# A change to a kernel

A Trainium2 kernel in raw Bass. Each change is traced through the code before it is run; then its result is given, and at the end why.

## The inputs

The reference program's inputs, by name, type and shape:

~~~text
x: float32 [1250, 512]
src: int32 [40000]
dst: int32 [40000]
edge_weight: float32 [40000]
L0_gnn_W_self: float32 [512, 512]
L0_gnn_W_neigh: float32 [512, 512]
L0_gnn_bias: float32 [512]
L0_gnn_gamma: float32 [512]
L0_gnn_beta: float32 [512]
L0_mix_Wq: float32 [512, 512]
L0_mix_bq: float32 [512]
L0_mix_Wk: float32 [512, 512]
L0_mix_bk: float32 [512]
L0_mix_Wv: float32 [512, 512]
L0_mix_bv: float32 [512]
L0_mix_Wo: float32 [512, 512]
L0_mix_bo: float32 [512]
L0_mix_W1: float32 [512, 256]
L0_mix_b1: float32 [256]
L0_mix_W2: float32 [256, 512]
L0_mix_b2: float32 [512]
L0_mix_g1: float32 [512]
L0_mix_be1: float32 [512]
L0_mix_g2: float32 [512]
L0_mix_be2: float32 [512]
L0_ffn_Wg: float32 [512, 16]
L0_ffn_bg: float32 [16]
L0_ffn_We: float32 [16, 512, 512]
L0_ffn_be: float32 [16, 512]
L1_gnn_W_conv: float32 [512, 128]
L1_gnn_b_conv: float32 [128]
L1_gnn_W_lin: float32 [128, 512]
L1_gnn_b_lin: float32 [512]
L1_mix_Wq: float32 [512, 512]
L1_mix_bq: float32 [512]
L1_mix_Wk: float32 [512, 512]
L1_mix_bk: float32 [512]
L1_mix_Wv: float32 [512, 512]
L1_mix_bv: float32 [512]
L1_mix_Wo: float32 [512, 512]
L1_mix_bo: float32 [512]
L1_mix_temperature: float32 [1]
L1_ffn_ln_g: float32 [512]
L1_ffn_ln_b: float32 [512]
L1_ffn_w_r: float32 [8, 512]
L1_ffn_b_r: float32 [8]
L1_ffn_W1: float32 [8, 512, 2048]
L1_ffn_b1: float32 [8, 2048]
L1_ffn_W2: float32 [8, 2048, 512]
L1_ffn_b2: float32 [8, 512]
~~~

## The kernel

This version passes the check below. Parts that the changes do not touch are left out, as marked.

~~~python
import math
from contextlib import ExitStack, contextmanager
import concourse.bass as bass
from concourse import mybir
ALU = mybir.AluOpType
ACT = mybir.ActivationFunctionType
F32 = mybir.dt.float32
F32R = mybir.dt.float32r
I32 = mybir.dt.int32
U32 = mybir.dt.uint32
BF16 = mybir.dt.bfloat16
AX_X = mybir.AxisListType.X
P = 128
D = 512
KD = D // P
NODES = 1250
NT = 125
T = NODES // NT
# ... lines 19 to 23 left out
BUCKET = 32
NB = -(-NODES // BUCKET)
# ... lines 26 to 28 left out
CHUNKS = GROUP // P
SLOTS_PER_P = NG * CHUNKS
ONE_HOT = T * BUCKET
DST = NB * BUCKET
SECTION = 40
# ... lines 34 to 36 left out
BANK = SECTION // BANKS
EXPERTS_0 = 16
EXPERTS = 8
DFF = 2048
GCN = 128
# ... lines 42 to 45 left out
        self.before, self.done, self.round, self.per_round = 0, 0, None, 0
# ... lines 47 to 55 left out
    def link(self, instruction):
        self.step(instruction)
        self.settle()
    @contextmanager
    def rounds(self, n, per_round):
        self.before, self.done = self.before + self.done, 0
# ... lines 62 to 65 left out
        self.before, self.done, self.round = self.before + n * per_round, 0, None
def staggered(steps, per_round, first, second, third, n=T, ways=2):
# ... lines 68 to 96 left out
def tile(a, t):
    return a[0:NT, t, :] if isinstance(t, int) else a[0:NT, bass.ds(t, 1), :].squeeze(1)
def column(a, t):
    return a[0:NT, t:t + 1] if isinstance(t, int) else a[0:NT, bass.ds(t, 1)]
# ... lines 101 to 104 left out
class Memory:
# ... lines 106 to 109 left out
    def sb(self, name, shape, dtype=F32):
        return self.stack.enter_context(self.nc.sbuf_tensor(self.prefix + name, shape, dtype))
    def psum(self, name, shape, dtype=F32):
        return self.stack.enter_context(self.nc.psum_tensor(self.prefix + name, shape, dtype))
# ... lines 114 to 123 left out
class Norm:
    def __init__(self, m, name):
        self.stats = m.sb(name + "_stats", [P, T, 6])
        self.mean, self.diff, self.var, self.std, self.rstd = (
            m.sb(f"{name}_{n}", [P, T]) for n in ("mean", "diff", "var", "std", "rstd"))
# ... lines 129 to 138 left out
    def variance(self, nc, steps, t=None):
        v = nc.vector
        mean, diff, var, std, rstd = (a[0:NT, :] if t is None else column(a, t)
# ... lines 142 to 164 left out
class Positions:
# ... lines 166 to 172 left out
        for buffer in (work[:].rearrange("p u d -> p (u d)"), work2[:].rearrange("p u d -> p (u d)"),
                       turned[:].rearrange("p u k n -> p (u k n)")):
# ... lines 175 to 180 left out
        self.before, self.ones = m.sb("before_h", [P, P], BF16), m.sb("ones_h", [P, P], BF16)
# ... lines 182 to 186 left out
        self.groups, self.groups_i, self.first, self.last = (
            m.sb("groups", [NB, 1]), m.sb("groups_i", [NB, 1], I32), m.sb("first", [NB, 1]), m.sb("last", [NB, 1]))
# ... lines 189 to 196 left out
    def section(self, a, n, j):
        at = n * SECTION + j * BANK
# ... lines 199 to 259 left out
    def bases(self, nc, dve, c, g):
# ... lines 261 to 274 left out
        v.tensor_tensor(self.base_h[:, 0, :], self.base, self.base_h[:, 1, :], ALU.subtract).then_inc(s["base_made"], 1)
# ... lines 276 to 278 left out
        v.tensor_copy(g.group_offset[0:1, :], self.table).then_inc(s["taken"], 2)
# ... lines 280 to 285 left out
    def ranks(self, nc, dve, c, g):
        s, v, r = self.s, nc.vector, slice(0, NT)
        for n in range(SECTIONS):
            at = slice(n * SECTION, (n + 1) * SECTION)
# ... lines 290 to 295 left out
            v.reduce_sum(rank.rearrange("p (j e) -> p j e", j=BANKS), self.chosen[r].rearrange("p j b e -> p j e b"),
                         AX_X).then_inc(s["taken"], 1)
            dve.wait_ge(s["taken"], n + 3)
# ... lines 299 to 305 left out
    def count(self, pe, g):
# ... lines 307 to 317 left out
        for n in range(SECTIONS):
            pe.wait_ge(s["taken"], n + 1 if n > 1 else 2)
# ... lines 320 to 327 left out
        self.x, self.xn = None, m.sb("xn_rows", [P, T, D])
        self.ones, self.ident = m.sb("ones", [P, P]), m.sb("ident", [P, P])
        self.before, self.iota = m.sb("before", [P, P]), m.sb("iota", [P, ONE_HOT])
# ... lines 331 to 344 left out
def load_matrix(sp, buffer, matrix, arrived):
    sp.dma_start(buffer[:], matrix.rearrange("(k p) n -> p k n", p=P)).then_inc(arrived, 16)
def load_row(sp, buffer, vector, arrived):
    sp.dma_start(buffer[:], vector.partition_broadcast(P)).then_inc(arrived, 16)
class Cut:
    def __init__(self, arena):
        self.arena, self.used = arena, 0
    def take(self, *shape):
        size = math.prod(shape)
        part = self.arena[:, self.used:self.used + size]
# ... lines 355 to 358 left out
            return part.rearrange("p (a b) -> p a b", a=shape[0])
        return part.rearrange("p (a b c) -> p a b c", a=shape[0], b=shape[1])
# ... lines 361 to 366 stand in the diff
        work, work2, wo, w1, w2, mixed_w = (cut.take(*shape) for shape in (
            (2, D), (2, D), (KD, D), (KD, 2 * P), (2, D), (KD, D)))
        kv_t, k_sum, q_sum, b2 = cut.take(KD, P), cut.take(D), cut.take(D), cut.take(D)
        assert cut.used <= 2 * T * DST
        w = {n: m.sb(n, [P, KD, D]) for n in ("Wq", "Wk", "Wv")}
        w["Wo"] = wo
        rows = {n: m.sb(n, [P, D]) for n in ("bq", "bk", "bv", "be1")}
        rows["b2"] = b2
        after = Cut(arena[:, 2 * T * DST + T * D:])
# ... lines 376 to 378 left out
        turned = m.sb("turned", [P, 2, KD, NT])
# ... lines 380 to 383 left out
        n1, n2, n3 = Norm(m, "n1"), Norm(m, "n2"), Norm(m, "n3")
        banks = m.psum("banks", [P, 8, D])
        ps_t = banks[:, 0:2, :]
# ... lines 387 to 400 left out
        def _(sp):
            positions.load(sp, A, g)
            for n in ("Wq", "Wk", "Wv"):
# ... lines 404 to 409 stand in the diff
            sp.dma_start(b1[:], A["L0_mix_b1"].rearrange("(k p) -> p k", p=P), allow_slow_non_contiguous=True).then_inc(s["weights"], 16)
            sp.wait_ge(positions.s["made"], 9)
            sp.dma_start(g.slot_rows.rearrange("(n p) d -> p n d", p=P),
# ... lines 413 to 419 stand in the diff
            sp.wait_ge(s["q_out"], T + 1)
            load_matrix(sp, w["Wq"], A["L0_gnn_W_neigh"], s["late_weights"])
            load_matrix(sp, w["Wk"], A["L0_gnn_W_self"], s["late_weights"])
            load_row(sp, rows["bq"], A["L0_gnn_bias"], s["late_weights"])
# ... lines 424 to 434 left out
        def _(dve):
# ... lines 436 to 443 left out
            n1.all_stats(nc, c, g.x)
            n1.variance(nc, c)
            with c.rounds(T // 2, 2) as j:
                for u in range(2):
                    t = j * 2 + u
                    c.step(n1.apply(nc, tile(g.xn, t), tile(g.x, t), t))
# ... lines 450 to 456 stand in the diff
                c.link(v.tensor_tensor(work[r, u, :], work[r, u, :], rows["g1"][r, :], ALU.mult))
                v.tensor_tensor(work[r, u, :], work[r, u, :], rows["be1"][r, :], ALU.add).then_inc(s["in_ready"], 1)
            def add_biases(t, u):
# ... lines 460 to 465 stand in the diff
            def dots(sink_to, source_to):
# ... lines 467 to 523 left out
            def attended(t, u):
                dve.wait_ge(s["d_done"], t + 3)
                c.link(v.tensor_tensor(work2[r, u, :], out(ps_b), rows["bo"][r, :], ALU.add))
                v.tensor_tensor(tile(v_, t), work2[r, u, :], tile(g.xn, t), ALU.add).then_inc(s["d_out"], 1)
# ... lines 528 to 537 left out
                c.link(v.tensor_tensor(work2[r, u, :], tile(v_, t), rows["b2"][r, :], ALU.add))
# ... lines 539 to 546 left out
        def _(act):
# ... lines 548 to 550 left out
            def copy_turned(done, ready, used, t, u):
                act.wait_ge(done, t + 3)
                act.wait_ge(used, t + 1)
                nc.scalar.copy(turned[:, u].rearrange("p k n -> p (k n)"), ps_t[:, u, 0:KD * NT]).then_inc(ready, 1)
            def evacuate(t, u):
                copy_turned(s["turned_out"], s["turned_ready"], s["v_done"], t, u)
# ... lines 557 to 562 left out
            def side(t):
# ... lines 564 to 566 left out
                nc.scalar.copy(turned[:, u].rearrange("p k n -> p (k n)"), ps_t[:, u, 0:KD * NT]).then_inc(s["side_ready"], 1)
                if t >= 2:
                    act.wait_ge(s[f"side_stored{u}"], 32 * (t // 2))
                for i, ps in enumerate((ps_a, ps_b)):
                    act.wait_ge(s["side_done"], 2 * t + i + 1)
                    nc.scalar.copy(side_out[0:NT, 2 * u + i, :], ps[0:NT, :]).then_inc(s["side_copied"], 1)
# ... lines 573 to 577 left out
            for i in range(KD):
                act.wait_ge(s["mix_done"], i + 1)
                nc.scalar.copy(mixed_w[:, i, :], (ps_b, ps_c)[i % 2]).then_inc(s["mix_out"], 1)
# ... lines 581 to 584 left out
            def gelu(t, u):
                act.wait_ge(s["h_done"], t + 3)
                act.wait_ge(s["f_done"], t + 1)
                nc.scalar.activation(hidden[:, u, 0, :], ps_a[:, 0:NT], ACT.Gelu, bias=b1[:, 0:1]).then_inc(s["h_ready"], 1)
                nc.scalar.activation(hidden[:, u, 1, :], ps_b[:, 0:NT], ACT.Gelu, bias=b1[:, 1:2]).then_inc(s["h_ready"], 1)
# ... lines 590 to 593 left out
        def _(pe):
            for n in ("turned_out", "v_done", "scaled_used", "w_used", "d_turned", "d_done", "f_turned", "h_done", "f_done"):
                pe.sem_inc(s[n], 2)
            pe.sem_inc(s["q_out"], 1)
            pe.sem_inc(s["k_out"], 1)
            pe.sem_inc(s["v_out"], 1)
            pe.sem_inc(s["d_out"], 1)
# ... lines 601 to 607 stand in the diff
                def f(t, u):
                    pe.wait_ge(ready, t + 1)
                    for i in range(KD):
                        last = pe.transpose(ps_t[:, u, i * NT:(i + 1) * NT], source[0:NT, u, i * P:(i + 1) * P],
# ... lines 612 to 653 left out
            def add_scaled(t, u):
# ... lines 655 to 658 left out
                if is_tile(t, T - 1):
                    pe.wait_ge(s["scaled_used"], T + 2)
                    pe.sem_inc(s["sums2_done"], 1)
# ... lines 662 to 665 left out
            def products(t, u):
# ... lines 667 to 673 left out
                if is_tile(t, T - 1):
                    pe.wait_ge(s["w_used"], T + 2)
                    pe.sem_inc(s["kv_done"], 1)
# ... lines 677 to 690 left out
            def ff_up(t, u):
                pe.wait_ge(s["f_ready"], t + 1)
                pe.wait_ge(s["h_ready"], t * 2 + 2)
# ... lines 694 to 698 left out
            def ff_down(t, u):
                pe.wait_ge(s["h_ready"], t * 2 + 4)
# ... lines 701 to 703 left out
                last.then_inc(s["f_done"], 1)
            staggered(b, 0, turn(s["f_in"], s["f_turned"], work), ff_up, ff_down)
# ... lines 706 to 712 stand in the diff
        m = Memory(nc, stack, "ad_")
        edges = m.sb("edges", [P, SLOTS_PER_P, 4])
        to = m.sb("to", [P, BUFS, CHUNKS, ONE_HOT], F32R)
        row, row_high, row_low = (m.sb(n, [P, BUFS, CHUNKS, P], F32R) for n in ("row", "row_high", "row_low"))
        ps = m.psum("ps", [P, BUFS, 2, 512])
        ps_w, ps_c = ps[:, :, 0, :], ps[:, :, 1, :]
        totals = arena[:, 0:2 * T * DST].rearrange("p (m b n) -> p m b n", m=2, b=T)
        weights = totals[:, 0]
        loaded, columns_made, rows_made, scaled, low_scaled, used, added, chain, arrived = (m.sem(n) for n in (
# ... lines 722 to 732 left out
        @block.sync
        def _(sp):
# ... lines 735 to 741 stand in the diff
            def build_rows(t, u):
                pool.wait_ge(used, t + 1)
                for c in range(pool_rows(t)):
                    last = nc.gpsimd.tensor_scalar(row[:, u, c, :], g.iota[:, 0:P], field(t, c, 0), None, ALU.is_equal)
                last.then_inc(rows_made, 1)
            def scale_low(t, u):
                pool.wait_ge(columns_made, t + 1)
                nc.gpsimd.tensor_tensor(row_low[:, u, CHUNKS - POOL_LOW:], row[:, u, CHUNKS - POOL_LOW:].bitcast(F32),
# ... lines 750 to 752 left out
        def _(dve):
# ... lines 754 to 762 left out
            def add(t, u):
                at = dve.value_load(g.group_offset[0:1, t:t + 1] if isinstance(t, int)
# ... lines 765 to 777 left out
        def _(act):
            act.wait_ge(loaded, 16)
            def scale(t, u):
                act.wait_ge(rows_made, t + 1)
# ... lines 782 to 789 left out
        def _(pe):
            pe.sem_inc(used, BUFS)
            pe.sem_inc(added, BUFS)
            def product(t, u):
                pe.wait_ge(columns_made, t + 1)
                pe.wait_ge(added, t + 1)
                pe.wait_ge(rows_made, t + 1)
# ... lines 797 to 806 left out
FT = DFF // P
FC = DFF // D
HALF = KD * DFF
class Experts:
    def __init__(self, nc, A, stack, arena):
        m = Memory(nc, stack, "ex_")
        self.up, self.down = A["L1_ffn_W1"], A["L1_ffn_W2"]
# ... lines 814 to 819 stand in the diff
        up, down = (w[e] if isinstance(e, int) else w[bass.ds(e, 1)].squeeze(0) for w in (self.up, self.down))
        at = 2 * u * HALF
        sp.dma_start(self.weights[:, at:at + HALF].rearrange("p (k f) -> p k f", k=KD),
                     up.rearrange("(k p) f -> p k f", p=P)).then_inc(self.loaded[u, "up"], 16)
        sp.dma_start(self.weights[:, at + HALF:at + 2 * HALF].rearrange("p (f d) -> p f d", f=FT),
# ... lines 825 to 829 left out
    for constant in (3.0, 12.0, 768.0):
# ... lines 831 to 834 left out
class Scalars:
    def __init__(self, m, name):
        self.stats, self.both = m.sb(name + "_stats", [P, 2, 6]), m.sb(name + "_both", [P, T, 2])
        self.value, self.y, self.off = (m.sb(f"{name}_{n}", [P, 2]) for n in ("value", "y", "off"))
        self.half_i = m.sb(name + "_half_i", [P, 2], I32)
        self.roots, self.lift = m.sb(name + "_roots", [P, T, 2]), m.sb(name + "_lift", [P, T])
    def mean(self, t):
        return self.both[0:NT, t, 0:1]
    def rstd(self, t):
        return self.roots[0:NT, t, 0:1]
    def second(self, t):
        return self.roots[0:NT, t, 1:2]
# ... lines 847 to 849 left out
    def one_root(self, v, c, t):
        value, y, off, half_i = (a[0:NT, 0:1] for a in (self.value, self.y, self.off, self.half_i))
        c.link(v.tensor_scalar(value, self.both[0:NT, t, 1:2], LN_EPS, None, ALU.add))
# ... lines 853 to 860 stand in the diff
        self.one_root(v, c, t)
    def take_twice(self, v, c, x, t):
        self.moments(v, c, x, t)
        c.step(v.tensor_scalar(self.value[0:NT, 0:1], self.both[0:NT, t, 1:2], LN_EPS, None, ALU.add))
# ... lines 865 to 871 stand in the diff
MID = HALF_T * NT
TURNS = ([("gate_w", 0)] + [("gate", t) for t in range(T)] + [("b1", 0)] + [("ln", t) for t in range(T)]
         + [("agg", t) for t in range(T)] + [("value", 0), ("value", 1), ("value", 2)]
         + [turn for t in range(T) for turn in ((("value", t + 3), ("row", t)) if t + 3 < T else (("row", t),))])
TURN = {key: n for n, key in enumerate(TURNS)}
def scatter_rows(nc, g, choices):
    for i in choices:
        n, t = divmod(i, T)
# ... lines 880 to 885 stand in the diff
        def at(first, *shape):
            size = math.prod(shape)
            part = arena[:, first:first + size]
            if len(shape) == 2:
# ... lines 890 to 901 stand in the diff
        agg_t = sums[:, T * GCN:T * GCN + T * NT].rearrange("p (t n) -> p t n", t=T)
        past = sums[:, 800:800 + SLOT_TILES * EXPERTS].rearrange("p (s e) -> p s e", e=EXPERTS)
        marks = sums[:, 2 * DST - T * P:].rearrange("p (t n) -> p t n", t=T)
        before_tile = sums[:, 1100:1100 + (T + 1) * EXPERTS].rearrange("p (t e) -> p t e", e=EXPERTS)
# ... lines 906 to 917 stand in the diff
        b_conv, temperature = m.sb("b_conv", [P, 1]), m.sb("temperature", [P, 1])
        small = [m.sb(f"small{i}", [P, T, HEADS]) for i in range(8)]
        qk, q_sum, k_sum, sink, alloc, comp, scale, tmp = small
# ... lines 921 to 925 left out
        in_tiles, ends, first_slot = (m.sb(n, [P, EXPERTS]) for n in ("in_tiles", "ends", "first_slot"))
# ... lines 927 to 935 stand in the diff
                 "logits_done picked counted odds_in odds2_ready slots_ready marked first_turned "
# ... lines 937 to 940 left out
        def turn_bank(key):
            return banks[:, 4 + TURN[key] % 2, :]
        def y_bank(t):
            return banks[0:NT, (0, 7)[t % 2], :]
# ... lines 945 to 954 stand in the diff
            load_row(sp, temperature, A["L1_mix_temperature"], s["tail_in"])
            sp.dma_start(b_conv[:], A["L1_gnn_b_conv"].rearrange("(p a) -> p a", a=1)).then_inc(s["tail_in"], 16)
            sp.wait_ge(s["product_done"], T)
            for buffer, name in ((wq, "Wq"), (wk, "Wk"), (wv, "Wv")):
                load_matrix(sp, buffer, A["L1_mix_" + name], s["qkv_in"])
            load_matrix(sp, w_conv, A["L1_gnn_W_conv"], s["qkv_in"])
            for buffer, name in ((bq, "mix_bq"), (bk, "mix_bk"), (bv, "mix_bv"), (b_lin, "gnn_b_lin"), (bo, "mix_bo")):
                load_row(sp, buffer, A["L1_" + name], s["qkv_in"])
            sp.dma_start(w_lin, A["L1_gnn_W_lin"]).then_inc(s["qkv_in"], 16)
            sp.wait_ge(s["chosen"], 1)
            e = sp.value_load(best[0:1, 0:1], min_val=0, max_val=EXPERTS_0 - 1)
# ... lines 966 to 973 stand in the diff
            sp.wait_ge(s["out_done"], T)
            x.load(sp, 1, 1)
            sp.wait_ge(s["tail_in"], 16 * 5)
        @block.gpsimd
        def _(pool):
            total = in_sum[r, 0, MID:]
            for b in range(1, T):
                if b > 1:
# ... lines 982 to 990 stand in the diff
                    pool.wait_ge(s["weight_summed"], b - 1)
                nc.gpsimd.tensor_tensor(total, total if b > 1 else weights[r, 0, :], weights[r, b, :],
                                        ALU.add).then_inc(s["weight_summed"], 1)
            pool.wait_ge(s["row_ready"], 1)
            for t in range(T):
                pool.wait_ge(s["ln_ready"], t + 1)
                nc.gpsimd.tensor_tensor(tile(g.x, t), tile(g.x, t), normed[r, t % 2, :], ALU.add).then_inc(s["pooled"], 1)
                pool.wait_ge(s["pooled"], 2 * t + 1)
                nc.gpsimd.tensor_tensor(tile(g.x, t), tile(g.x, t), b_lin[r], ALU.add).then_inc(s["pooled"], 1)
# ... lines 1000 to 1002 left out
        def _(act):
            def evacuate(key, to, bank):
                n = TURN[key]
                act.wait_ge(s["turned_out"], n + 1)
                nc.scalar.copy(to, bank).then_inc(s["moved_out"], 1)
            evacuate(("gate_w", 0), gate_t, turn_bank(("gate_w", 0))[:, 0:KD * EXPERTS_0].rearrange("p (k e) -> p k e", k=KD))
            def ec_normal(t):
                act.wait_ge(s["ec_ready"], t + 1)
                if t >= 2:
                    act.wait_ge(s["turned_out"], TURN["gate", t - 2] + 1)
                nc.scalar.activation(normed[r, t % 2, :], tile(g.x, t), ACT.Identity, bias=column(n1.lift, t),
                                     scale=n1.rstd(t)).then_inc(s["ec_normed"], 1)
# ... lines 1015 to 1034 left out
            def agg_out(t):
                act.wait_ge(s["agg_done"], t + 1)
                if t >= 2:
# ... lines 1038 to 1043 stand in the diff
                    evacuate(("agg", t - 1), agg_t[:, t - 1, :], turn_bank(("agg", t - 1))[:, 0:NT])
            evacuate(("agg", T - 1), agg_t[:, T - 1, :], turn_bank(("agg", T - 1))[:, 0:NT])
            def value_out(t):
                if t >= 2:
                    act.wait_ge(s["out_done"], t - 1)
                evacuate(("value", t), turned[:, t % 2, :], turn_bank(("value", t))[:, 0:KD * NT])
# ... lines 1050 to 1060 stand in the diff
                lift(t)
                if t + 3 < T:
                    value_out(t + 3)
                row_out(t)
# ... lines 1065 to 1071 stand in the diff
            c = Steps(dve, s["chain"])
            v.reduce_sum(in_sum[r, 0, 0:MID], counts[r, :, 0:MID].rearrange("p b n -> p n b"), AX_X).then_inc(s["summed"], 1)
            def degrees_in(i):
                part = in_degree[r, i * HALF_T:(i + 1) * HALF_T]
                dve.wait_ge(s["degrees"], i + 1)
# ... lines 1077 to 1083 stand in the diff
                v.scalar_tensor_tensor(tile(g.x, t), banks[r, t % 3, :], column(in_degree, t), tile(g.x, t),
                                       ALU.mult, ALU.add).then_inc(s["taken"], 1)
# ... lines 1086 to 1092 stand in the diff
            def inverse_root():
                dve.wait_ge(s["weight_degrees"], 1)
                c.link(v.tensor_scalar(positive[r, :], banks[r, 6, 0:T], 0.0, None, ALU.is_gt))
                c.link(v.tensor_tensor(degree[r, :], banks[r, 6, 0:T], positive[r, :], ALU.mult))
                c.link(v.tensor_tensor(degree[r, :], degree[r, :], positive[r, :], ALU.subtract))
# ... lines 1098 to 1110 left out
            v.tensor_scalar(spread, g.ones[er, :], logit[:, 0:1], None, ALU.mult).then_inc(s["logits"], 1)
# ... lines 1112 to 1115 left out
            v.tensor_scalar(shifted[:], scores, top0[:, 0:1], None, ALU.subtract).then_inc(s["shifted_ready"], 1)
# ... lines 1117 to 1120 left out
            dve.wait_ge(s["tail_in"], 16 * 5)
            c.link(v.reciprocal(temperature[:], temperature[:]))
            dve.wait_ge(s["qkv_in"], 16 * 10)
# ... lines 1124 to 1126 left out
            v.tensor_tensor(b_lin, b_lin, banks[:, 6, :], ALU.add).then_inc(s["row_ready"], 1)
            dve.wait_ge(s["row_ready"], 1)
            dve.wait_ge(s["fetched"], 32)
            def after_expert(t):
# ... lines 1131 to 1135 left out
                if t >= 2:
                    dve.wait_ge(s["turned_out"], TURN["ln", t - 2] + 1)
                    dve.wait_ge(s["pooled"], 2 * t - 3)
                v.tensor_scalar(normed[r, t % 2, :], tile(g.x, t), n1.mean(t), n1.rstd(t), ALU.subtract,
                                ALU.mult).then_inc(s["ln_ready"], 1)
            def add_biases(t):
                for name, bank, bias, to in (("q", 1, bq, qw[r, t % 2, :]), ("k", 2, bk, kw[r, t % 2, :]),
                                             ("v", 3, bv, tile(g.xn, t))):
                    dve.wait_ge(s[name + "_done"], t + 1)
                    v.tensor_tensor(to, banks[r, bank, :], bias[r], ALU.add).then_inc(s[name + "_out"], 1)
                dve.wait_ge(s["conv_done"], t + 1)
                v.tensor_scalar(conv[r, t, :], banks[r, 6, 0:GCN], column(g.dinv, t), None, ALU.mult).then_inc(s["conv_out"], 1)
# ... lines 1148 to 1174 left out
            v.tensor_tensor(comp[r], comp[r], comp[r], ALU.subtract).then_inc(s["comp_in"], 1)
# ... lines 1176 to 1181 left out
            def value(t):
                if t >= 2:
                    dve.wait_ge(s["turned_out"], TURN["value", t - 2] + 1)
                v.tensor_tensor(heads(scaled[r, t % 2, :]), heads(tile(g.xn, t)), over_head(tile(scale, t)),
                                ALU.mult).then_inc(s["value_ready"], 1)
            def out(t):
                dve.wait_ge(s["out_done"], t + 1)
                dve.wait_ge(s["pooled"], 2 * t + 2)
                v.tensor_tensor(tile(g.x, t), tile(g.x, t), y_bank(t), ALU.add).then_inc(s["out_taken"], 1)
                dve.wait_ge(s["out_taken"], t + 1)
# ... lines 1192 to 1201 stand in the diff
            for t in range(T):
                out(t)
                if t + 3 < T:
                    value(t + 3)
# ... lines 1206 to 1220 left out
            v.tensor_tensor(odds[r, :], top[1][r, :], top[0][r, :], ALU.subtract).then_inc(s["odds_in"], 1)
# ... lines 1222 to 1241 left out
            for t in range(T):
                v.tensor_scalar(marks[r, t, :], g.iota[r, 0:P], column(least, t), None, ALU.is_equal).then_inc(s["marked"], 1)
# ... lines 1244 to 1269 left out
        def _(pe):
            def ring(key):
                n = TURN[key]
                if n >= 2:
                    pe.wait_ge(s["moved_out"], n - 1)
                return turn_bank(key)
            def arrived(key):
                pe.wait_ge(s["moved_out"], TURN[key] + 1)
            def turn_tile(key, rows):
# ... lines 1279 to 1281 left out
                last.then_inc(s["turned_out"], 1)
            def degrees(n, bank, tiles, done):
# ... lines 1284 to 1287 left out
            def product(t):
                if t >= 3:
                    pe.wait_ge(s["taken"], t - 2)
# ... lines 1291 to 1293 left out
                last.then_inc(s["product_done"], 1)
# ... lines 1295 to 1304 left out
            for t in range(T):
                product(t)
                if t == 1:
                    pe.wait_ge(s["summed"], 1)
                    degrees(0, 6, range(HALF_T), s["degrees"])
# ... lines 1310 to 1316 stand in the diff
                                            g.ident[0:EXPERTS_0, 0:EXPERTS_0])
                    last.then_inc(s["turned_out"], 1)
                if t == 6:
                    pe.wait_ge(s["weight_summed"], T - 1)
                    degrees(1, 6, range(T), s["weight_degrees"])
# ... lines 1322 to 1332 left out
            pe.wait_ge(s["tail_in"], 16 * 5)
            pe.transpose(ring(("b1", 0))[:, 0:P], b1_rows, g.ident[:]).then_inc(s["turned_out"], 1)
            pe.wait_ge(s["qkv_in"], 16 * 10)
            pe.wait_ge(s["spread_ready"], 1)
            pe.matmul(banks[:, 6, :], conv_spread, w_lin, start=True, stop=True).then_inc(s["row_done"], 1)
# ... lines 1338 to 1374 left out
            def gather_turn(t):
                pe.wait_ge(s["agg_out"], t + 1)
                pe.transpose(ring(("agg", t))[:, 0:NT], agg[r, t % 2, :], g.ident[r, r]).then_inc(s["turned_out"], 1)
# ... lines 1378 to 1385 left out
                turn_tile(("value", t), scaled[r, t % 2, :])
# ... lines 1387 to 1400 left out
            pe.wait_ge(s["rest_in"], 48)
# ... lines 1402 to 1406 left out
            for t in range(T):
# ... lines 1408 to 1411 left out
                pe.wait_ge(s["rows_made"], t + 1)
                turn_tile(("row", t), tile(g.xn, t))
# ... lines 1414 to 1419 left out
            pe.matmul(banks[r, 2, 0:half_n], g.before[r, r], picked, start=True, stop=True).then_inc(s["counted"], 1)
            pe.matmul(banks[:, 2, half_n:2 * half_n], g.ones[r, :], picked, start=True, stop=True).then_inc(s["counted"], 1)
# ... lines 1422 to 1428 left out
def expert_tiles(nc, A, g, x):
    with ExitStack() as stack:
        m = Memory(nc, stack, "et_")
        turned, hidden_t = x.turned, m.sb("hidden_t", [P, FT, P])
        rows_in, y = m.sb("rows_in", [P, D]), m.sb("y", [P, D])
        b2, marks = m.sb("b2", [P, EXPERTS, D]), m.sb("marks", [P, T, P])
        turned_marks = hidden_t[:].rearrange("p f n -> p (f n)")[:, 0:T * NT]
        ps_t, ps_y = m.psum("ps_t", [P, D]), m.psum("ps_y", [P, D])
# ... lines 1437 to 1456 left out
        def _(sp):
# ... lines 1458 to 1465 left out
            for t in range(T):
                sp.wait_ge(s["summed"], t + 1)
# ... lines 1468 to 1470 left out
        def _(pool):
            def announce(e):
                for part in ("up", "down"):
                    pool.wait_ge(x.loaded[e % 2, part], 16 * (e // 2 + 1))
                    pool.sem_inc(s["weights_ready"], 1)
# ... lines 1476 to 1483 left out
            pool.sem_inc(s["low_done"], 1)
# ... lines 1485 to 1489 left out
            for t in range(T):
# ... lines 1491 to 1494 left out
                nc.gpsimd.tensor_tensor(g.x[0:NT, t, :], g.x[0:NT, t, :], g.xn[0:NT, t, :], ALU.add).then_inc(s["low_added"], 1)
            pool.wait_ge(s["low_added"], T)
            pool.wait_ge(s["y_stored"], last_end(pool) * 16)
            pool.sem_inc(s["all_done"], 1)
# ... lines 1499 to 1503 left out
            for t in range(T):
                pool.wait_ge(g.gathered[t], 16)
                nc.gpsimd.tensor_scalar(g.xn[0:NT, t, :], g.xn[0:NT, t, :], g.gates[0:NT, 1, t:t + 1], None,
                                        ALU.mult).then_inc(s["high_scaled"], 1)
                pool.wait_ge(s["high_scaled"], t + 1)
                nc.gpsimd.tensor_tensor(g.x[0:NT, t, :], g.x[0:NT, t, :], g.xn[0:NT, t, :], ALU.add).then_inc(s["high_added"], 1)
            pool.wait_ge(s["high_added"], T)
        @block.vector
# ... lines 1512 to 1518 stand in the diff
                                        ALU.is_equal, ALU.mult).then_inc(s["marked"], 1)
            dve.wait_ge(s["b2_in"], 16)
            with used_tiles(dve) as t:
# ... lines 1522 to 1525 left out
                nc.vector.tensor_tensor(y[:], ps_y[:], b2[:, bass.ds(e, 1), :].squeeze(1), ALU.add).then_inc(s["y_out"], 1)
            for t in range(T):
                dve.wait_ge(s["high_added"], t + 1)
                dve.wait_ge(s["last_done"], t + 1)
                nc.vector.tensor_tensor(g.x[0:NT, t, :], g.x[0:NT, t, :], ps_last[0:NT, t % 4, :], ALU.add).then_inc(s["summed"], 1)
            dve.wait_ge(s["summed"], T)
        @block.scalar
        def _(act):
            def load_rows(t):
                act.dma_start(rows_in[:], in_rows[bass.ds(t, 1)].squeeze(0)).then_inc(s["rows_loaded"], 16)
# ... lines 1536 to 1550 left out
            for n, first in enumerate(range(0, T, KD)):
                act.wait_ge(s["marks_turned"], n + 1)
                size = min(KD, T - first) * NT
                nc.scalar.copy(turned_marks[:, first * NT:first * NT + size], mark_bank(n)[:, 0:size]).then_inc(s["marks_ready"], 1)
            act.wait_ge(s["y_stored"], last_end(act) * 16)
            act.sem_inc(s["finished"], 1)
            act.wait_ge(s["rows_loaded"], last_end(act) * 16 + 16)
            act.sem_inc(s["finished"], 1)
            act.wait_ge(s["finished"], 2)
        @block.tensor
        def _(pe):
            pe.sem_inc(s["hidden_ready"], 2)
            pe.sem_inc(s["tiles_done"], 1)
# ... lines 1564 to 1568 left out
            for n, amount in (("rows_loaded", 16), ("rows_turned", 1), ("rows_ready", 1)):
                pe.sem_inc(s[n], amount)
            with used_tiles(pe) as t:
                e = entry(pe, x.expert_of, t, EXPERTS - 1)
                buffer = entry(pe, x.buffer_of, t, 1)
                pe.wait_ge(s["rows_ready"], t + 1)
                pe.wait_ge(s["weights_ready"], e * 2 + 1)
                for u in range(2):
                    with pe.If(buffer == u):
                        for f in range(FC):
                            pe.wait_ge(s["hidden_ready"], t * FC + (f + 1))
                            for i in range(KD):
                                for k in range(KD):
                                    at = 2 * u * HALF + k * DFF + (f * KD + i) * P
# ... lines 1583 to 1597 left out
            pe.wait_ge(s["rows_ready"], last_end(pe) + 1)
# ... lines 1599 to 1603 left out
            for t in range(T):
                pe.wait_ge(s["marks_ready"], t // KD + 1)
                if t >= 4:
                    pe.wait_ge(s["summed"], t - 3)
                pe.matmul(ps_last[0:NT, t % 4, :], turned_marks[:, t * NT:(t + 1) * NT], y[:], start=True,
                          stop=True).then_inc(s["last_done"], 1)
def program(nc, A):
    with ExitStack() as stack:
        g = Shared(nc, stack)
        arena = Memory(nc, stack).sb("arena", [P, 2 * 2 * HALF])
        weights, counts = (arena[:, i * T * DST:(i + 1) * T * DST].rearrange("p (t n) -> p t n", t=T) for i in range(2))
        rows = arena[:, 2 * T * DST:2 * T * DST + T * D].rearrange("p (t d) -> p t d", t=T)
        g.x = rows
# ... lines 1617 to 1623 stand in the diff
def kernel(**inputs):
    import numpy as _np
# ... lines 1626 to 1629 left out
    arrays, A = {}, {}
# ... lines 1631 to 1636 left out
        A[name] = nc.dram_tensor(name, a.shape, _mybir.dt.from_np(a.dtype), kind="ExternalInput").ap()
# ... lines 1638 to 1641 left out
~~~

## The check

Each version is built for the chip and then run in the instruction-level simulator with its race detector on. The run must end, and the outputs must be finite and agree with the reference within bounds. A version can fail by a data race, a semaphore race, a deadlock, NaN or inf, wrong values, a read of memory that it has not written, or a refusal by the build. The simulator fills memory that was never written with NaN and refuses most reads of bytes that still belong to an earlier tile.

## Change 1, to the kernel above

~~~diff
--- before.py
+++ after.py
@@ -361,6 +361,7 @@
 def flow_attention(nc, A, g, arena):
     with ExitStack() as stack:
         m = Memory(nc, stack, "fa_")
+        beta = m.sb("beta", [P, D])
         cut = Cut(arena)
         qkv = cut.take(3, T, D)
         q, k, v_ = (qkv[:, i] for i in range(3))
@@ -404,6 +405,7 @@
                 load_matrix(sp, w[n], A["L0_mix_" + n], s["weights"])
             for n in ("g1", "be1", "bq", "bk", "bv", "g2", "be2", "bo", "b2"):
                 load_row(sp, rows[n], A["L0_mix_" + n], s["weights"])
+            load_row(sp, beta, A["L0_gnn_beta"], s["weights"])
             load_matrix(sp, w["Wo"], A["L0_mix_Wo"], s["weights"])
             load_matrix(sp, w1, A["L0_mix_W1"], s["weights"])
             load_matrix(sp, w2, A["L0_mix_W2"], s["weights"])
@@ -413,7 +415,7 @@
                          positions.zeros[:].unsqueeze(1).broadcast_to([P, g.slot_tiles, D])).then_inc(positions.s["zeroed"], 16)
             sp.dma_start(g.slot_out.rearrange("(n p) d -> p n d", p=P),
                          positions.zeros[:].unsqueeze(1).broadcast_to([P, SLOT_TILES + 1, D])).then_inc(positions.s["zeroed"], 16)
-            sp.wait_ge(s["weights"], 16 * 16)
+            sp.wait_ge(s["weights"], 16 * 17)
             sp.wait_ge(positions.s["zeroed"], 32)
             sp.wait_ge(g.x_loaded, 16)
             sp.wait_ge(s["v_done"], T + 2)
@@ -450,7 +452,7 @@
             c.settle()
             n2.all_stats(nc, c, g.xn)
             n2.variance(nc, c)
-            dve.wait_ge(s["weights"], 16 * 16)
+            dve.wait_ge(s["weights"], 16 * 17)
             def prepare(t, u):
                 dve.wait_ge(s["turned_out"], t + 1)
                 c.link(n2.apply(nc, work[r, u, :], tile(g.xn, t), t))
@@ -460,6 +462,7 @@
                 for name, ps, to in (("q", ps_a, q), ("k", ps_b, k), ("v", ps_c, v_)):
                     dve.wait_ge(s[name + "_done"], t + (3 if name == "v" else 1))
                     v.tensor_tensor(tile(to, t), out(ps), rows["b" + name][r, :], ALU.add).then_inc(s[name + "_out"], 1)
+            c.link(v.tensor_tensor(b2, b2, beta[:], ALU.add))
             staggered(c, 4, prepare, add_biases, nothing)
             def softened(ps, to):
                 c.step(v.tensor_scalar(to[:], ps, FLOW_EPS, None, ALU.add))
@@ -601,7 +604,7 @@
             pe.sem_inc(s["f_out"], 1)
             pe.sem_inc(s["h_ready"], 2)
             positions.count(pe, g)
-            pe.wait_ge(s["weights"], 16 * 16)
+            pe.wait_ge(s["weights"], 16 * 17)
             b = Steps(pe, s["allocated"])
             ones = g.ones[0:NT, :]
             def turn(ready, done, source):
@@ -706,7 +709,7 @@
             pe.wait_ge(s["h_ready"], T * 2 + 2)
             for t in range(SIDE[1], T):
                 side(t)
-def adjacency(nc, g, arena):
+def adjacency(nc, A, g, x, arena):
     BUFS = 4
     POOL_LOW = 1
     with ExitStack() as stack:
@@ -735,7 +738,11 @@
             sp.dma_start(edges[:], g.sorted_edges.rearrange("(p s) f -> p s f", p=P)).then_inc(loaded, 16)
             sp.wait_ge(loaded, 16)
             sp.dma_start(g.xn[0:NT], g.neighbour.rearrange("(t p) d -> p t d", p=NT)).then_inc(arrived, 16)
-            sp.wait_ge(arrived, 16)
+            late = 2 * T * DST + T * D
+            load_row(sp, arena[:, late:late + D], A["L0_gnn_gamma"], arrived)
+            sp.dma_start(arena[0:EXPERTS_0, late + 2 * D:late + 3 * D], A["L0_ffn_Wg"]).then_inc(arrived, 16)
+            sp.dma_start(x.gate_b[:], A["L0_ffn_bg"].rearrange("(e a) -> e a", a=1)).then_inc(arrived, 16)
+            sp.wait_ge(arrived, 64)
         @block.gpsimd
         def _(pool):
             pool.wait_ge(loaded, 16)
@@ -814,6 +821,8 @@
         self.weights = arena
         self.b1, self.turned = m.sb("b1", [P, EXPERTS * FT]), m.sb("turned", [P, KD, P])
         self.ends, self.low_end = m.sb("ends", [P, EXPERTS], I32), m.sb("low_end", [P, 1], I32)
+        self.gate_b = m.sb("gate_b", [EXPERTS_0, 1])
+        self.ln_g, self.ln_b = m.sb("ln_g", [P, KD]), m.sb("ln_b", [P, KD])
         self.expert_of, self.buffer_of = m.sb("expert_of", [P, SLOT_TILES], I32), m.sb("buffer_of", [P, SLOT_TILES], I32)
         self.loaded = {(u, part): m.sem(f"loaded{u}_{part}") for u in range(2) for part in ("up", "down")}
     def load(self, sp, e, u):
@@ -853,8 +862,8 @@
         c.link(v.tensor_scalar(half_i, value.bitcast(I32), 1, None, ALU.logical_shift_right))
         c.link(v.tensor_scalar(y.bitcast(I32), half_i, -1.0, ROOT_SEED, ALU.mult, ALU.add))
         for constant in (3.0, 12.0, 768.0):
-            c.link(v.scalar_tensor_tensor(off, y, value, y, ALU.mult, ALU.mult))
-            c.link(v.scalar_tensor_tensor(y, off, -constant, y, ALU.add, ALU.mult))
+            c.link(v.tensor_scalar(off, y, value, y, ALU.mult, ALU.mult))
+            c.link(v.tensor_scalar(y, off, -constant, y, ALU.add, ALU.mult))
         c.link(v.tensor_scalar(self.rstd(t), y, -1.0 / 8192, None, ALU.mult))
     def take(self, v, c, x, t):
         self.moments(v, c, x, t)
@@ -865,7 +874,7 @@
         c.link(v.tensor_scalar(self.value[0:NT, 1:2], self.both[0:NT, t, 1:2], 1.0 + LN_EPS, LN_EPS * LN_EPS, ALU.mult, ALU.add))
         inverse_square_root(v, c, self.roots[0:NT, t, :], self.value[0:NT, :], self.half_i[0:NT, :], self.y[0:NT, :], self.off[0:NT, :])
     def lifted(self, v, t):
-        return v.scalar_tensor_tensor(column(self.lift, t), self.mean(t), -1.0, self.rstd(t), ALU.mult, ALU.mult)
+        return v.tensor_scalar(column(self.lift, t), self.mean(t), -1.0, self.rstd(t), ALU.mult, ALU.mult)
 A_LAG = 4
 EARLY = 7
 HALF_T = T // 2
@@ -880,6 +889,10 @@
         nc.gpsimd.indirect_dma_start(
             g.slot_rows, bass.IndirectOffsetOnAxis(ap=g.slots[0:NT, n, t:t + 1], axis=0),
             g.xn[0:NT, t, :], None).then_inc(g.rows_scattered, 16)
+def turned_in(nc, out, turned, x):
+    for k in range(KD):
+        last = nc.scalar.activation(out[:, k, :], turned[:, k, :], ACT.Identity, bias=x.ln_b[:, k:k + 1], scale=x.ln_g[:, k:k + 1])
+    return last
 def nodes(nc, A, g, x, arena, weights, counts, h):
     with ExitStack() as stack:
         m = Memory(nc, stack, "no_")
@@ -890,12 +903,12 @@
                 return part.rearrange("p (a b) -> p a b", a=shape[0])
             return part
         late = 2 * T * DST + T * D
-        expert, gamma, beta = at(late, KD, D), at(late, D), at(late + D, D)
+        expert, gamma = at(late, KD, D), at(late, D)
         gate_w, gate_t = at(late + 2 * D, D), at(late + 3 * D, KD, EXPERTS_0)
         early = T * DST
         wq, wk, wv, wo = (at(early + i * KD * D, KD, D) for i in range(4))
         w_conv, w_lin = at(early + 16 * D, KD, GCN), at(early + 17 * D, D)
-        bq, bk, bv, b_lin, bo, ln_g, ln_b = (at(early + (18 + i) * D, D) for i in range(7))
+        bq, bk, bv, b_lin, bo = (at(early + (18 + i) * D, D) for i in range(5))
         sums = m.sb("sums", [P, 2 * DST])
         in_sum = sums[:].rearrange("p (m n) -> p m n", m=2)
         conv = sums[:, 0:T * GCN].rearrange("p (t n) -> p t n", t=T)
@@ -906,12 +919,12 @@
         normed, turned = m.sb("normed", [P, 2, D]), m.sb("turned", [P, 2, KD * NT])
         qw, kw, both = m.sb("qw", [P, 2, D]), m.sb("kw", [P, 2, D]), m.sb("both", [P, D])
         scaled, turned_row, b1_rows, conv_spread = kw, qw, both[:, 0:P], both[:, P:2 * P]
-        agg = m.sb("agg", [P, 2, GCN])
+        agg = normed[:, 0, 0:2 * GCN].rearrange("p (u n) -> p u n", u=2)
         be = x.turned[:].rearrange("p k n -> p (k n)")
         in_degree, degree, positive, guess, root_y, root_off = (
             m.sb(n, [P, T]) for n in ("in_degree", "degree", "positive", "guess", "root_y", "root_off"))
         half_i = m.sb("half_i", [P, T], I32)
-        gate_b, logit = m.sb("gate_b", [EXPERTS_0, 1]), m.sb("logit", [EXPERTS_0, 1])
+        gate_b, logit = x.gate_b, m.sb("logit", [EXPERTS_0, 1])
         spread = qw[0:EXPERTS_0, 0, 0:P]
         shifted, odds0 = m.sb("shifted", [P, EXPERTS_0]), m.sb("odds0", [P, EXPERTS_0])
         top0, total, best = m.sb("top0", [P, 8]), m.sb("total", [P, 1]), m.sb("best", [P, 8], U32)
@@ -927,9 +940,9 @@
         spare, last_tile = sums[:, 1200:1200 + 2 * T].rearrange("p (n t) -> p n t", n=2), total
         in_tiles_i, tile_expert = m.sb("in_tiles_i", [P, EXPERTS], I32), m.sb("tile_expert", [P, SLOT_TILES])
         n1 = Scalars(m, "n1")
-        whole = m.sb("whole", [P, T])
+        whole, shift = m.sb("whole", [P, T]), m.sb("shift", [P, T])
         banks = m.psum("banks", [P, 8, D])
-        names = ("rows_in own_in qkv_in rest_in tail_in moved half_summed weight_summed summed degrees weight_degrees product_done taken "
+        names = ("own_in qkv_in rest_in tail_in half_summed weight_summed summed degrees weight_degrees product_done taken "
                  "ec_ready ec_normed turned_out moved_out gate_done logits scored shifted_ready chosen fetched odds_ready gate_ready "
                  "spread_ready row_done row_ready y_done y_taken ln_ready pooled q_done k_done v_done conv_done q_out k_out v_out conv_out "
                  "q_ready k_ready dotted comp_in comp_ready agg_done agg_out value_ready out_done out_taken h_ready lifted rows_made "
@@ -945,10 +958,6 @@
         @block.sync
         def _(sp):
             sp.dma_start(g.x[0:NT], g.own.rearrange("(t p) d -> p t d", p=NT)).then_inc(s["own_in"], 16)
-            load_row(sp, gamma, A["L0_gnn_gamma"], s["rows_in"])
-            load_row(sp, beta, A["L0_gnn_beta"], s["rows_in"])
-            sp.dma_start(gate_w[0:EXPERTS_0], A["L0_ffn_Wg"]).then_inc(s["rows_in"], 16)
-            sp.dma_start(gate_b[:], A["L0_ffn_bg"].rearrange("(e a) -> e a", a=1)).then_inc(s["rows_in"], 16)
             sp.dma_start(b1_rows, A["L1_ffn_b1"].rearrange("e (f p) -> (e f) p", p=P)).then_inc(s["tail_in"], 16)
             load_matrix(sp, router, A["L1_ffn_w_r"], s["tail_in"])
             load_row(sp, router_b, A["L1_ffn_b_r"], s["tail_in"])
@@ -966,8 +975,9 @@
             sp.dma_start(expert, A["L0_ffn_We"][bass.ds(e, 1)].squeeze(0).rearrange("(k p) n -> p k n", p=P)).then_inc(s["fetched"], 16)
             sp.dma_start(be, A["L0_ffn_be"][bass.ds(e, 1)].squeeze(0).partition_broadcast(P)).then_inc(s["fetched"], 16)
             load_matrix(sp, wo, A["L1_mix_Wo"], s["rest_in"])
-            load_row(sp, ln_g, A["L1_ffn_ln_g"], s["rest_in"])
-            load_row(sp, ln_b, A["L1_ffn_ln_b"], s["rest_in"])
+            for buffer, name in ((x.ln_g, "ln_g"), (x.ln_b, "ln_b")):
+                sp.dma_start(buffer[:], A["L1_ffn_" + name].rearrange("(k p) -> p k", p=P),
+                             allow_slow_non_contiguous=True).then_inc(s["rest_in"], 16)
             sp.wait_ge(s["agg_done"], T)
             x.load(sp, 0, 0)
             sp.wait_ge(s["rows_made"], T)
@@ -982,9 +992,6 @@
                     pool.wait_ge(s["half_summed"], b - 1)
                 nc.gpsimd.tensor_tensor(total, total if b > 1 else counts[r, 0, MID:], counts[r, b, MID:],
                                         ALU.add).then_inc(s["half_summed"], 1)
-            pool.wait_ge(s["rows_in"], 64)
-            for t in range(T):
-                nc.gpsimd.tensor_tensor(tile(h, t), tile(h, t), beta[r], ALU.add).then_inc(s["moved"], 1)
             total = in_sum[r, 1, :]
             for b in range(1, T):
                 if b > 1:
@@ -1038,6 +1045,7 @@
                     act.wait_ge(s["turned_out"], TURN["agg", t - 2] + 1)
                 nc.scalar.activation(agg[r, t % 2, :], banks[r, 1 + t % 3, 0:GCN], ACT.Copy,
                                      scale=column(g.dinv, t)).then_inc(s["agg_out"], 1)
+            act.wait_ge(s["pooled"], 2 * T - 3)
             for t in range(T):
                 agg_out(t)
                 if t:
@@ -1050,11 +1058,16 @@
             def row_out(t):
                 if t >= 2:
                     act.wait_ge(s["logits_done"], t - 1)
-                evacuate(("row", t), turned_row[:, t % 2, 0:KD * NT], turn_bank(("row", t))[:, 0:KD * NT])
+                act.wait_ge(s["turned_out"], TURN["row", t] + 1)
+                turned_in(nc, turned_row[:, t % 2, 0:KD * NT].rearrange("p (k n) -> p k n", k=KD),
+                          turn_bank(("row", t))[:, 0:KD * NT].rearrange("p (k n) -> p k n", k=KD), x).then_inc(s["moved_out"], 1)
             def lift(t):
                 act.wait_ge(s["h_ready"], t + 1)
+                nc.scalar.activation(tile(g.xn, t), tile(g.x, t), ACT.Identity, bias=column(shift, t),
+                                     scale=n1.second(t)).then_inc(s["rows_made"], 1)
                 nc.scalar.activation(tile(g.x, t), tile(g.x, t), ACT.Identity, bias=column(n1.lift, t),
                                      scale=column(whole, t)).then_inc(s["lifted"], 1)
+            act.wait_ge(s["rest_in"], 48)
             for t in range(3):
                 value_out(t)
             for t in range(T):
@@ -1065,7 +1078,7 @@
             act.wait_ge(s["odds_in"], 1)
             nc.scalar.activation(odds[r, :], odds[r, :], ACT.Exp).then_inc(s["odds2_ready"], 1)
             act.wait_ge(s["first_turned"], 1)
-            nc.scalar.copy(x.turned[:].rearrange("p k n -> p (k n)"), banks[:, 3, :])
+            turned_in(nc, x.turned, banks[:, 3, :].rearrange("p (k n) -> p k n", k=KD), x)
         @block.vector
         def _(dve):
             v = nc.vector
@@ -1077,7 +1090,6 @@
                 c.link(v.tensor_scalar(part, banks[r, (6, 3)[i], i * HALF_T:(i + 1) * HALF_T], 1.0, None, ALU.max))
                 c.link(v.reciprocal(part, part))
             degrees_in(0)
-            dve.wait_ge(s["rows_in"], 64)
             dve.wait_ge(s["own_in"], 16)
             def combine(t):
                 dve.wait_ge(s["product_done"], t + 1)
@@ -1086,7 +1098,6 @@
                 dve.wait_ge(s["taken"], t + 1)
                 n1.take(v, c, tile(g.x, t), t)
                 c.link(v.scalar_tensor_tensor(tile(g.x, t), tile(g.x, t), n1.mean(t), gamma[r], ALU.subtract, ALU.mult))
-                dve.wait_ge(s["moved"], t + 1)
                 c.link(v.scalar_tensor_tensor(tile(g.x, t), tile(g.x, t), n1.rstd(t), tile(h, t), ALU.mult, ALU.add))
                 n1.take(v, c, tile(g.x, t), t)
                 n1.lifted(v, t).then_inc(s["ec_ready"], 1)
@@ -1192,10 +1203,8 @@
                 n1.take_twice(v, c, tile(g.x, t), t)
                 c.step(n1.lifted(v, t))
                 c.step(v.tensor_scalar(column(whole, t), n1.rstd(t), 1.0, None, ALU.add))
-                v.tensor_scalar(tile(g.xn, t), tile(g.x, t), n1.mean(t), n1.second(t), ALU.subtract, ALU.mult).then_inc(s["h_ready"], 1)
-                dve.wait_ge(s["h_ready"], t + 1)
-                c.link(v.tensor_tensor(tile(g.xn, t), tile(g.xn, t), ln_g[r], ALU.mult))
-                v.tensor_tensor(tile(g.xn, t), tile(g.xn, t), ln_b[r], ALU.add).then_inc(s["rows_made"], 1)
+                c.link(v.tensor_scalar(column(shift, t), n1.mean(t), -1.0, n1.second(t), ALU.mult, ALU.mult))
+                dve.sem_inc(s["h_ready"], 1)
             dve.wait_ge(s["rest_in"], 48)
             for t in range(3):
                 value(t)
@@ -1310,7 +1319,6 @@
                 if t == 2:
                     pe.wait_ge(s["half_summed"], T - 1)
                     degrees(0, 3, range(HALF_T, T), s["degrees"])
-                    pe.wait_ge(s["rows_in"], 64)
                     bank = ring(("gate_w", 0))
                     for k in range(KD):
                         last = pe.transpose(bank[:, k * EXPERTS_0:(k + 1) * EXPERTS_0], gate_w[0:EXPERTS_0, k * P:(k + 1) * P],
@@ -1512,7 +1520,10 @@
         def _(dve):
             def move_turned(t):
                 dve.wait_ge(s["rows_turned"], t + 1)
-                nc.vector.tensor_copy(turned[:].rearrange("p k n -> p (k n)"), ps_t[:]).then_inc(s["rows_ready"], 1)
+                for k in range(KD):
+                    last = nc.vector.tensor_scalar(turned[:, k, :], ps_t[:, k * P:(k + 1) * P], x.ln_g[:, k:k + 1], x.ln_b[:, k:k + 1],
+                                                   ALU.mult, ALU.add)
+                last.then_inc(s["rows_ready"], 1)
             nc.vector.memset(y[:], 0.0).then_inc(s["y_out"], 1)
             for t in range(T):
                 nc.vector.tensor_scalar(marks[0:NT, t, :], g.iota[0:NT, 0:P], g.in_last[0:NT, t:t + 1], g.gates[0:NT, 1, t:t + 1],
@@ -1617,7 +1628,7 @@
         flow_attention(nc, A, g, arena)
         with ExitStack() as layer:
             x = Experts(nc, A, layer, arena)
-            adjacency(nc, g, arena)
+            adjacency(nc, A, g, x, arena)
             g.x = Memory(nc, layer).sb("x_rows", [P, T, D])
             nodes(nc, A, g, x, arena, weights, counts, rows)
             expert_tiles(nc, A, g, x)
~~~

### Trace

1. Hunks in order.
   - Flow attention: new SBUF `beta` [P, 512]; one more load on `weights`; three waits go from 256 to 272; DVE adds `beta` into `b2`.
   - `adjacency`: takes `A` and `x`; three more DMAs on `arrived` (gamma, gate_w, `x.gate_b`); wait becomes 64.
   - `Experts`: new `gate_b`, `ln_g`, `ln_b` [P, 4].
   - `one_root` and `lifted`: `scalar_tensor_tensor` becomes `tensor_scalar` with pointer scalars.
   - New helper `turned_in`, four ACT activations.
   - `nodes`: `beta`, `ln_g`, `ln_b` rows leave the arena; `agg` becomes a view of `normed[:, 0, 0:256]`; new `shift`; semaphores `rows_in` and `moved` go; Pool's beta adds go; ACT waits `pooled` and `rest_in`; ACT makes `g.xn` rows; gain and bias move to the transposed side.
   - `expert_tiles`: `move_turned` applies gain and bias.

2. Count of `weights`. Wq, Wk, Wv give 3; nine rows give 12; beta 13; Wo, w1, w2 16; b1 17. 17 × 16 = 272, the value in SP, DVE and PE. All loads are required at that value, so no subset can meet it.

3. The add into `b2`. `rows["b2"] = b2` is an arena cut, loaded on all 128 partitions, and DVE has passed 272 first. `c.link` steps and settles before `staggered`. The visible reader is `v.tensor_tensor(work2..., tile(v_, t), rows["b2"]...)`, once per tile, on DVE afterwards. Does the shift leak into `side`, which uses W_neigh and W_self? PE runs `side` for tiles up to `SIDE[1]` elsewhere and only the rest after the feed-forward wait, so its source looks not to be the final output; its source line is left out. In `nodes`, `combine` reads `h`, to which the removed Pool line added the same beta. The sum keeps its terms.

4. Space in flow attention. Growth is 2 KiB; the total cannot be formed because many allocations are left out. In the node scope 1 KiB of `agg` goes and tens of bytes come.

5. Adjacency loads. `late` = 25600 + 5120 = 30720. Gamma takes 30720..31231, gate_w 31744..32255 on 16 partitions; the arena has 4 × 8192 = 32768 columns. Adjacency's `totals` end at 25600 and `rows` at 30720, so neither overlaps. Four DMAs on `arrived` make 64 and SP waits for 64. `nodes` names the same places: `at(late, D)` and `at(late + 2 * D, D)`. With the block finished, the removed `rows_in` waits in DVE, Pool and PE have nothing left to guard. `expert` still covers these bytes only after `chosen`, as before.

6. Removed `moved`. Pool no longer writes `h` in `nodes`; DVE only reads it. Pool goes straight to `weight_summed`, writing `in_sum[r, 1, :]`, distinct from half 0. PE still waits T - 1 = 9 for each sum.

7. `one_root`. `off = (y*value)*y` and `y = (off - constant)*y` keep their values. Both scalars are fp32 [125, 1]; the Trainium skill (VectorE perf modes) allows [P, 1] scalars, two of them sharing a dtype. Each is linked, so a scalar is not read stale. `lifted` gives -mean·rstd as before.

8. `agg` over `normed[:, 0]`. 2 × 128 = 256 columns fit in 512. Who still reads slot 0? The last even LN tile is t = 8, read by Pool and by PE. Pool's first add of t = 8 brings `pooled` to 17, and its second add waits for 17, so 17 cannot be met without that read. ACT waits 2·10 - 3 = 17. t = 9 is in slot 1. PE's transpose of LN t = 8 precedes: ACT's evacuations follow `TURNS`, where every ("ln", t) stands before ("agg", 0). Could the wait deadlock? Pool reaches 17 on `ln_ready` from DVE, which waits for LN turns and Pool, and for other work of PE and ACT that comes before ACT's new wait. No agg result is upstream. DVE's `value` writes `scaled`, which is `kw`, not `normed`.

9. DVE in `out(t)`. lifted and whole are steps, shift is linked, then `dve.sem_inc(s["h_ready"], 1)`. A bare sequencer increment is no completion signal by itself, but link's settle waits for the chain first. At t = 0, 5 and 9 this holds alike. `shift` = -mean·second, and ACT computes second·x + shift, equal to the old (x - mean)·second.

10. ACT's write of `g.xn[t]` against DVE's `value(t)` read. For t = 0, 1, 2 `value_out(t)` precedes the loop; for t = 5 it ran in trip 2; for t = 9 in trip 6. Each waited `turned_out` of that value turn, which PE gave after `value_ready`. Ordered. The following activation itself reads `g.x[t]` and overwrites it in place. Nothing of tile t is written by DVE after `h_ready`.

11. `rows_made` users. PE waits t + 1, then transposes `xn[t]`. SP waits T; ACT's tenth increment follows `h_ready` 10, so DVE's reads are still behind it. Scatter needs slots, which need all logits, hence all rows.

12. `row_out`. It waits `turned_out`, runs four pieces of 125 columns, and the last increments `moved_out`; ACT is FIFO, so one increment covers four. Order lift, value t + 3, row t matches `TURNS`. The gain index is k·128 + p, as is the transposed row. `rest_in` carries Wo, ln_g, ln_b = 48, and ACT waits for 48 before use. SP issues these after `chosen` and before `agg_done`, so no cycle forms.

13. Consumers of un-gained rows. `slot_rows` now hold plain normalized rows. Tiles read later pass `move_turned`, with `ps_t * ln_g + ln_b`; the first tile passes `turned_in` from bank 3 into `x.turned`. Router input passes `row_out`. Each path applies the gain once. Empty slots become ln_b rather than 0, finite and multiplied by zero marks or never gathered. `move_turned` reads one PSUM tensor and SBUF scalars, legal for VectorE; PE waits for `rows_ready`, raised by the last of four in DVE's strict FIFO.

14. Weighing. No fault follows from the printed lines. The riskiest new access is ACT's write of `agg` over `normed` slot 0, closed by `act.wait_ge(s["pooled"], 2 * T - 3)`; next is ACT's write of `g.xn`, closed through `value_out`. Residual doubt lies in the 2 KiB of flow attention and the unseen source of `side`. The forecast is a pass.

Verdict before the run: it passes the check (chance of passing: 85 in 100).

### Result

The version passed the check.

## Why change 1 passed

A near version failed with a data race:

~~~text
RaceCondition: Single-core race (core 0)
WRITE(no_normed) without proper synchronization with prior op READ(no_normed) which is Pool instruction #782, but this WRITE is only synchronized with Pool instructions through #780.
Prior Instruction I-7718 :  PL TensorTensor wait:S[no_ln_ready]>=9 out=[dt.float32@x_rows_set+4096:[[5120, 125], [1, 512]]] in=[dt.float32@x_rows_set+4096:[[5120, 125], [1, 512]], dt.float32@no_normed_set:[[1024, 125], [1, 512]]] op=AluOpType.add  update:S[no_pooled]++1
[cut]
~~~

From that version to this one:

~~~diff
--- before.py
+++ after.py
@@ -1046,4 +1046,5 @@
                 nc.scalar.activation(agg[r, t % 2, :], banks[r, 1 + t % 3, 0:GCN], ACT.Copy,
                                      scale=column(g.dinv, t)).then_inc(s["agg_out"], 1)
+            act.wait_ge(s["pooled"], 2 * T - 3)
             for t in range(T):
                 agg_out(t)
~~~

The change makes `agg` a view of `normed[:, 0, 0:2 * GCN]`. Slot 0 is where DVE puts the even LN tiles, and Pool adds them into `g.x`. With T = 10, the last even tile is t = 8. `act.wait_ge(s["pooled"], 2 * T - 3)` holds ACT's first `agg_out` until `pooled` is 17. Two increments per tile make 17 the first add of t = 8. Its second add waits for `2 * t + 1` = 17 and does not read `normed`. Tile 9 lies in slot 1.

The near version lacked only this line. Its message names a write of `no_normed` against a Pool read waiting on `S[no_ln_ready]>=9`, which is t = 8. The write was ordered only through Pool #780, two before #782. That fits DVE's `dve.wait_ge(s["pooled"], 2 * t - 3)` for t = 9: it is 15, the first add of t = 7. The chain through `turned_out` carries PE's reads, not Pool's last one. The writer is likely ACT's `agg_out`, since the message is cut.

The rule is from the code and message: a write through a view that reuses a buffer must be ordered after every engine's last read of the bytes it shares. The Trainium skill's overview says engines synchronize only through semaphores. Behaviour on a chip was not run.

The trace in hindsight. Step 8 decided it: it asked who still reads slot 0, found Pool's first add of t = 8, and counted `pooled` to 2·8 + 1 = 17 against ACT's 2·10 - 3 = 17. Step 3 rested on the left-out source line of `side`, and step 4 could form no space total; the pass settles both doubts for this check. Step 9 leaned on `settle`, and step 10 on `value` lines partly left out.

To carry over. When a buffer becomes a view of another engine's ring slot, find each engine's last read of that slot and check that the new writer is ordered after it, by a wait for that count or a later one or through a chain that covers it, since a chain through other engines may stop one use short.
